# A change to a kernel

A Trainium2 kernel in Tile for eight cores. Each change is traced through the code before it is run; then its result is given, and at the end why.

## The inputs

From the reference program:

~~~python
kernel_name = 'mk_pixart_resid_d1_seqx_r4_3f8715'
~~~

The reference program's inputs, by name, type and shape, before any split over the cores:

~~~text
x: bfloat16 [16, 128, 256]
ctx_1024: bfloat16 [16, 128, 256]
condB_tau: bfloat16 [16]
fside_BxS2_0: bfloat16 [16, 128]
L0_xcond_Wq: bfloat16 [256, 256]
L0_xcond_bq: bfloat16 [256]
L0_xcond_Wk: bfloat16 [256, 256]
L0_xcond_bk: bfloat16 [256]
L0_xcond_Wv: bfloat16 [256, 256]
L0_xcond_bv: bfloat16 [256]
L0_xcond_Wo: bfloat16 [256, 256]
L0_xcond_bo: bfloat16 [256]
L0_ffn_W1: bfloat16 [8, 256, 1024]
L0_ffn_b1: bfloat16 [8, 1024]
L0_ffn_W2: bfloat16 [8, 1024, 256]
L0_ffn_b2: bfloat16 [8, 256]
L0_ffn_Wr: bfloat16 [256, 8]
L0_ffn_br: bfloat16 [8]
~~~

## The kernel

This version passes the check below.

~~~python
import concourse.bass as bass
from concourse import mybir
from concourse.masks import make_identity
BF = mybir.dt.bfloat16
F32 = mybir.dt.float32
AF = mybir.ActivationFunctionType
OP = mybir.AluOpType
AX = mybir.AxisListType
def input_shard_spec():
    c = ("core_a", "core_b", "hbm")
    return {
        "x": (c, None, None),
        "ctx_1024": (c, None, None),
        "condB_tau": (c,),
        "fside_BxS2_0": (c, None),
    }
def kernel(tc, ins, outs):
    nc = tc.nc
    out = outs[0]
    x_d, ctx_d = ins["x"], ins["ctx_1024"]
    with (
        tc.sbuf_pool(name="const", bufs=1) as cp,
        tc.sbuf_pool(name="work", bufs=2) as wp,
        tc.tile_pool(name="ps", bufs=8, space=bass.MemoryType.PSUM) as pp,
    ):
        def psum(shape, dt=F32):
            return pp.tile(shape, dt, name="ps", tag="ps")
        ctx = cp.tile([128, 2, 256], BF, name="ctx")
        x = cp.tile([128, 2, 256], BF, name="x")
        nc.sync.dma_start(out=ctx[:], in_=ctx_d[:, :, :].rearrange("b s d -> s b d"))
        nc.scalar.dma_start(out=x[:], in_=x_d[:, :, :].rearrange("b s d -> s b d"))
        W = {}
        for n, eng in (("k", nc.sync), ("q", nc.scalar), ("v", nc.sync), ("o", nc.scalar)):
            W[n] = cp.tile([128, 2, 256], BF, name="W" + n)
            eng.dma_start(out=W[n][:], in_=ins["L0_xcond_W" + n][:, :].rearrange("(t p) i -> p t i", p=128))
        tau = cp.tile([128, 2], BF, name="tau")
        nc.gpsimd.dma_start(out=tau[:], in_=ins["condB_tau"][:].unsqueeze(0).broadcast_to([128, 2]))
        ident = cp.tile([128, 128], BF, name="ident")
        make_identity(nc, ident[:])
        ones1 = cp.tile([1, 128], BF, name="ones1")
        nc.vector.memset(ones1[:], 1.0)
        aq_l = cp.tile([2, 16, 32], BF, name="aq_l")
        ak_l = cp.tile([2, 16, 32], BF, name="ak_l")
        aq_r = cp.tile([2, 2, 128], BF, name="aq_r")
        ak_r = cp.tile([2, 2, 128], BF, name="ak_r")
        for t in (aq_l, ak_l):
            nc.vector.memset(t[:], 0.0)
            nc.vector.memset(t[:, :, 16:17], 1.0)
            nc.vector.memset(t[0:1, :, 16:17], 0.0)
        nc.vector.memset(ak_l[0:1, :, 17:18], -1.0)
        nc.vector.memset(aq_r[:], 4.0)
        nc.vector.memset(ak_r[:], 4.0)
        nc.gpsimd.dma_start(out=aq_l[0:1, :, 0:16], in_=ins["L0_xcond_bq"][:].rearrange("(o h c) -> o h c", o=1, c=16))
        nc.gpsimd.dma_start(out=ak_l[0:1, :, 0:16], in_=ins["L0_xcond_bk"][:].rearrange("(o h c) -> o h c", o=1, c=16))
        nc.gpsimd.dma_start(out=ak_r[1:2], in_=ins["fside_BxS2_0"][:, :].unsqueeze(0))
        nc.vector.tensor_copy(aq_r[0:1], tau[0:1, :].unsqueeze(2).broadcast_to([1, 2, 128]))
        nc.vector.tensor_scalar(aq_r[:], aq_r[:], 0.25, None, OP.mult)
        nc.vector.tensor_scalar(ak_r[:], ak_r[:], 0.25, None, OP.mult)
        bv = cp.tile([1, 256], BF, name="bv")
        bo = cp.tile([1, 256], BF, name="bo")
        nc.gpsimd.dma_start(out=bv[:], in_=ins["L0_xcond_bv"][:].unsqueeze(0))
        nc.gpsimd.dma_start(out=bo[:], in_=ins["L0_xcond_bo"][:].unsqueeze(0))
        b1r = cp.tile([64, 128], BF, name="b1r")
        nc.gpsimd.dma_start(out=b1r[:], in_=ins["L0_ffn_b1"][:, :].rearrange("e (j p) -> (e j) p", p=128))
        b2 = cp.tile([8, 256], BF, name="b2")
        nc.gpsimd.dma_start(out=b2[:], in_=ins["L0_ffn_b2"][:, :])
        wr = cp.tile([128, 2, 8], BF, name="wr")
        nc.gpsimd.dma_start(out=wr[:], in_=ins["L0_ffn_Wr"][:, :].rearrange("(t p) e -> p t e", p=128))
        br = cp.tile([1, 8], BF, name="br")
        nc.gpsimd.dma_start(out=br[:], in_=ins["L0_ffn_br"][:].unsqueeze(0))
        w1, w2 = [], []
        for e in range(8):
            a = cp.tile([128, 2, 1024], BF, name=f"w1_{e}")
            nc.sync.dma_start(out=a[:], in_=ins["L0_ffn_W1"][e].rearrange("(k p) n -> p k n", p=128))
            w1.append(a)
            b = cp.tile([128, 8, 256], BF, name=f"w2_{e}")
            nc.sync.dma_start(out=b[:], in_=ins["L0_ffn_W2"][e].rearrange("(j p) d -> p j d", p=128))
            w2.append(b)
        mhalf = cp.tile([128, 2], F32, name="mhalf")
        nc.vector.memset(mhalf[:], -0.5)
        def stats(src, b, mv):
            st = wp.tile([128, 6], F32, name="st")
            nc.vector.bn_stats(st[:], src)
            nc.vector.bn_aggr(mv[:, b, :], st[:])
        def rstd_of(mv, rs):
            nc.vector.tensor_scalar(rs[:], mv[:, :, 1], 1e-5, None, OP.add)
            nc.gpsimd.tensor_tensor(rs[:], rs[:], mhalf[:], OP.pow)
        mv1 = cp.tile([128, 2, 2], F32, name="mv1")
        rs1 = cp.tile([128, 2], F32, name="rs1")
        for b in range(2):
            stats(x[:, b, :], b, mv1)
        rstd_of(mv1, rs1)
        rt1 = cp.tile([128, 2], F32, name="rt1")
        nc.vector.scalar_tensor_tensor(rt1[:], rs1[:], 0.25, tau[:], OP.mult, OP.mult)
        xs = cp.tile([128, 2, 256], BF, name="xs")
        for b in range(2):
            nc.vector.tensor_scalar(xs[:, b, :], x[:, b, :], mv1[:, b, 0:1], rt1[:, b : b + 1], OP.subtract, OP.mult)
        def transp(src, dst_fn, eng):
            ps = psum([128, 2, 256], BF)
            for kt in range(2):
                for t in range(2):
                    nc.tensor.transpose(ps[:, kt, t * 128 : (t + 1) * 128], src[:, t, kt * 128 : (kt + 1) * 128], ident[:])
            dst_fn(ps)
        wkT = cp.tile([128, 2, 16, 32], BF, name="wkT")
        wqT = cp.tile([128, 2, 16, 32], BF, name="wqT")
        nc.gpsimd.memset(wkT[:], 0.0)
        nc.gpsimd.memset(wqT[:], 0.0)
        wvT = cp.tile([128, 2, 256], BF, name="wvT")
        woT = cp.tile([128, 2, 256], BF, name="woT")
        ctxT = cp.tile([128, 2, 256], BF, name="ctxT")
        xsT = cp.tile([128, 2, 256], BF, name="xsT")
        def padcopy(dst, eng):
            def f(ps):
                for kt in range(2):
                    eng(out=dst[:, kt, :, 0:16], in_=ps[:, kt, :].rearrange("p (h c) -> p h c", c=16))
            return f
        vcopy = nc.vector.tensor_copy
        acopy = nc.scalar.copy
        transp(ctx, lambda ps: acopy(out=ctxT[:], in_=ps[:]), None)
        transp(W["k"], padcopy(wkT, acopy), None)
        transp(W["q"], padcopy(wqT, acopy), None)
        transp(xs, lambda ps: vcopy(out=xsT[:], in_=ps[:]), None)
        transp(W["v"], lambda ps: acopy(out=wvT[:], in_=ps[:]), None)
        transp(W["o"], lambda ps: acopy(out=woT[:], in_=ps[:]), None)
        qt = cp.tile([128, 4, 256], BF, name="qt")
        kt_ = cp.tile([128, 4, 256], BF, name="kt")
        for dst, wT, src, al, ar, cpy in ((kt_, wkT, ctxT, ak_l, ak_r, vcopy), (qt, wqT, xsT, aq_l, aq_r, acopy)):
            for o2 in range(2):
                ps = psum([128, 2, 256])
                for o in range(2):
                    ot = o2 * 2 + o
                    sl = slice(ot * 4, ot * 4 + 4)
                    nc.tensor.matmul(ps[:, o, :], lhsT=al[:, sl, :], rhs=ar[:], start=True, stop=False)
                    for k in range(2):
                        nc.tensor.matmul(ps[:, o, :], lhsT=wT[:, k, sl, :], rhs=src[:, k, :], start=False, stop=(k == 1))
                cpy(out=dst[:, o2 * 2 : o2 * 2 + 2, :], in_=ps[:])
        va = cp.tile([128, 2, 16, 17], BF, name="va")
        nc.gpsimd.memset(va[:, :, :, 16:17], 1.0)
        for b in range(2):
            ps = psum([128, 16, 16])
            nc.tensor.matmul(ps[:], lhsT=ones1[:], rhs=bv[:], start=True, stop=False)
            for k in range(2):
                nc.tensor.matmul(ps[:], lhsT=ctxT[:, k, b * 128 : b * 128 + 128], rhs=wvT[:, k, :], start=False, stop=(k == 1))
            vcopy(out=va[:, b, :, 0:16], in_=ps[:])
        x2 = cp.tile([128, 2, 256], F32, name="x2")
        msp = cp.tile([128, 2, 4, 4, 32], BF, name="msp")
        nc.gpsimd.memset(msp[:], 0.0)
        for b in range(2):
            tb = slice(b * 128, b * 128 + 128)
            pa = psum([128, 4, 128])
            nc.tensor.matmul(pa[:], lhsT=ident[:], rhs=qt[:, :, tb], start=True, stop=False, skip_group_check=True)
            for j in range(4):
                ps = psum([128, 4, 128])
                r = slice(32 * j, 32 * j + 32)
                for ot in range(4):
                    nc.tensor.matmul(ps[:, ot, :], lhsT=qt[r, ot, tb], rhs=kt_[r, ot, tb], start=True, stop=True)
                with nc.allow_low_precision(reason="row max in bf16"):
                    nc.vector.tensor_reduce(out=msp[:, b, :, j, 17], in_=ps[:], axis=AX.X, op=OP.max)
            for ot in range(4):
                nc.tensor.matmul(pa[:, ot, :], lhsT=msp[:, b, ot], rhs=ident[:], start=False, stop=True, skip_group_check=True)
            qa = wp.tile([128, 4, 128], BF, name="qa")
            acopy(out=qa[:], in_=pa[:])
            po = psum([128, 16, 17])
            for j in range(4):
                ps = psum([128, 4, 128])
                r = slice(32 * j, 32 * j + 32)
                for ot in range(4):
                    nc.tensor.matmul(ps[:, ot, :], lhsT=kt_[r, ot, tb], rhs=qa[r, ot, :], start=True, stop=True)
                pt = wp.tile([128, 4, 128], BF, name="pt", bufs=4)
                nc.scalar.activation(pt[:], ps[:], AF.Exp)
                for ot in range(4):
                    h = ot * 4 + j
                    nc.tensor.matmul(po[:, h, :], lhsT=pt[:, ot, :], rhs=va[:, b, h, :], start=True, stop=True)
            rec = wp.tile([128, 16], F32, name="rec")
            nc.vector.reciprocal(rec[:], po[:, :, 16])
            at = wp.tile([128, 16, 16], BF, name="at")
            nc.vector.tensor_tensor(at[:], po[:, :, 0:16], rec[:].unsqueeze(2).broadcast_to([128, 16, 16]), OP.mult)
            pt_ = psum([128, 2, 128], BF)
            for k in range(2):
                nc.tensor.transpose(pt_[:, k, :], at[:].rearrange("p h c -> p (h c)")[:, k * 128 : k * 128 + 128], ident[:])
            atT = wp.tile([128, 2, 128], BF, name="atT")
            vcopy(out=atT[:], in_=pt_[:])
            pr = psum([128, 256])
            nc.tensor.matmul(pr[:], lhsT=ones1[:], rhs=bo[:], start=True, stop=False)
            for k in range(2):
                nc.tensor.matmul(pr[:], lhsT=atT[:, k, :], rhs=woT[:, k, :], start=False, stop=(k == 1))
            nc.vector.tensor_tensor(x2[:, b, :], pr[:], x[:, b, :], OP.add)
        mv2 = cp.tile([128, 2, 2], F32, name="mv2")
        rs2 = cp.tile([128, 2], F32, name="rs2")
        for b in range(2):
            stats(x2[:, b, :], b, mv2)
        rstd_of(mv2, rs2)
        xl = cp.tile([128, 2, 256], BF, name="xl")
        for b in range(2):
            nc.vector.tensor_scalar(xl[:, b, :], x2[:, b, :], mv2[:, b, 0:1], rs2[:, b : b + 1], OP.subtract, OP.mult)
        xlT = cp.tile([128, 2, 256], BF, name="xlT")
        transp(xl, lambda ps: vcopy(out=xlT[:], in_=ps[:]), None)
        wgt = cp.tile([128, 2, 8], F32, name="wgt")
        wT = cp.tile([8, 256], BF, name="wT")
        wb = cp.tile([128, 2, 8], BF, name="wb")
        for b in range(2):
            pl = psum([128, 8])
            nc.tensor.matmul(pl[:], lhsT=ones1[:], rhs=br[:], start=True, stop=False)
            for k in range(2):
                nc.tensor.matmul(pl[:], lhsT=xlT[:, k, b * 128 : b * 128 + 128], rhs=wr[:, k, :], start=False, stop=(k == 1))
            mx = wp.tile([128, 8], F32, name="mx")
            nc.vector.max(mx[:], pl[:])
            nm = wp.tile([128, 1], F32, name="nm")
            nc.vector.tensor_scalar(nm[:], mx[:, 0:1], -1.0, None, OP.mult)
            ex = wp.tile([128, 8], F32, name="ex")
            nc.scalar.activation(ex[:], pl[:], AF.Exp, bias=nm[:])
            em = wp.tile([128, 8], F32, name="em")
            nc.vector.scalar_tensor_tensor(em[:], pl[:], mx[:, 1:2], ex[:], OP.is_ge, OP.mult)
            sm = wp.tile([128, 1], F32, name="sm")
            nc.vector.reduce_sum(sm[:], em[:], axis=AX.X)
            nc.vector.reciprocal(sm[:], sm[:])
            nc.vector.tensor_scalar(wgt[:, b, :], em[:], sm[:], None, OP.mult)
            vcopy(out=wb[:, b, :], in_=wgt[:, b, :])
        pw = psum([8, 256], BF)
        for b in range(2):
            nc.tensor.transpose(pw[:, b * 128 : b * 128 + 128], wb[:, b, :], ident[:])
        vcopy(out=wT[:], in_=pw[:])
        pb = psum([128, 64], BF)
        nc.tensor.transpose(pb[:], b1r[:], ident[0:64, 0:64])
        b1T = cp.tile([128, 64], F32, name="b1T")
        vcopy(out=b1T[:], in_=pb[:])
        acc = cp.tile([128, 2, 256], F32, name="acc")
        for b in range(2):
            pc = psum([128, 256])
            nc.tensor.matmul(pc[:], lhsT=wT[:, b * 128 : b * 128 + 128], rhs=b2[:], start=True, stop=True)
            nc.vector.tensor_tensor(acc[:, b, :], pc[:], x2[:, b, :], OP.add)
        ob = cp.tile([128, 2, 256], BF, name="ob")
        for e in range(8):
            h = wp.tile([128, 8, 256], BF, name="h")
            for j2 in range(4):
                ps = psum([128, 2, 256])
                for jj in range(2):
                    j = j2 * 2 + jj
                    for k in range(2):
                        nc.tensor.matmul(ps[:, jj, :], lhsT=w1[e][:, k, j * 128 : j * 128 + 128], rhs=xlT[:, k, :], start=(k == 0), stop=(k == 1))
                    nc.scalar.activation(h[:, j, :], ps[:, jj, :], AF.Gelu_apprx_tanh, bias=b1T[:, e * 8 + j : e * 8 + j + 1])
            for b in range(2):
                py = psum([128, 256])
                for j in range(8):
                    nc.tensor.matmul(py[:], lhsT=h[:, j, b * 128 : b * 128 + 128], rhs=w2[e][:, j, :], start=(j == 0), stop=(j == 7))
                dst = ob if e == 7 else acc
                nc.vector.scalar_tensor_tensor(dst[:, b, :], py[:], wgt[:, b, e : e + 1], acc[:, b, :], OP.mult, OP.add)
        every = cp.tile([128, 8, 512], BF, name="every")
        with tc.collective(replica_groups=[list(range(8))], shared_outs=[every[:]], sems=1) as cc:
            (recv,) = cc.sems
            inc = cc.remote_dma_broadcast_einops(every[:], ob[:].rearrange("p b d -> p (b d)"), remote_sem=recv, repeat="R p f -> S p R f")
            cc.wait_inc(recv, 16, acquire=[every[:]])
        nc.sync.dma_start(
            out=out[:, :, :].rearrange("(r b) s d -> s r b d", b=2),
            in_=every[:].rearrange("p r (b d) -> p r b d", b=2),
        )
~~~

## The check

Each version is built for the chip and then run in the instruction-level simulator with its race detector on. The run must end, and the outputs must be finite and agree with the reference within bounds. A version can fail by a data race, a semaphore race, a deadlock, NaN or inf, wrong values, a read of memory that it has not written, or a refusal by the build. The simulator fills memory that was never written with NaN and refuses most reads of bytes that still belong to an earlier tile. Tile gives a tile its slot at its first write; tiles of one tag take their slots in the order in which the code first writes them, while other ready work may be reordered; a deadlock over slots is found when the kernel is built.

## Change 1, to the kernel above

~~~diff
--- before.py
+++ after.py
@@ -3,9 +3,13 @@
 from concourse.masks import make_identity
 BF = mybir.dt.bfloat16
 F32 = mybir.dt.float32
+F16 = mybir.dt.float16
+I32 = mybir.dt.int32
+U32 = mybir.dt.uint32
 AF = mybir.ActivationFunctionType
 OP = mybir.AluOpType
 AX = mybir.AxisListType
+ET = mybir.EngineType
 def input_shard_spec():
     c = ("core_a", "core_b", "hbm")
     return {
@@ -16,241 +20,460 @@
     }
 def kernel(tc, ins, outs):
     nc = tc.nc
-    out = outs[0]
-    x_d, ctx_d = ins["x"], ins["ctx_1024"]
     with (
         tc.sbuf_pool(name="const", bufs=1) as cp,
         tc.sbuf_pool(name="work", bufs=2) as wp,
-        tc.tile_pool(name="ps", bufs=8, space=bass.MemoryType.PSUM) as pp,
+        tc.tile_pool(name="ps", bufs=1, space=bass.MemoryType.PSUM) as pp,
+        tc.manual_schedule(engines={ET.PE, ET.DVE, ET.Activation, ET.Pool, ET.SP}),
     ):
-        def psum(shape, dt=F32):
-            return pp.tile(shape, dt, name="ps", tag="ps")
-        ctx = cp.tile([128, 2, 256], BF, name="ctx")
-        x = cp.tile([128, 2, 256], BF, name="x")
-        nc.sync.dma_start(out=ctx[:], in_=ctx_d[:, :, :].rearrange("b s d -> s b d"))
-        nc.scalar.dma_start(out=x[:], in_=x_d[:, :, :].rearrange("b s d -> s b d"))
-        W = {}
-        for n, eng in (("k", nc.sync), ("q", nc.scalar), ("v", nc.sync), ("o", nc.scalar)):
-            W[n] = cp.tile([128, 2, 256], BF, name="W" + n)
-            eng.dma_start(out=W[n][:], in_=ins["L0_xcond_W" + n][:, :].rearrange("(t p) i -> p t i", p=128))
-        tau = cp.tile([128, 2], BF, name="tau")
-        nc.gpsimd.dma_start(out=tau[:], in_=ins["condB_tau"][:].unsqueeze(0).broadcast_to([128, 2]))
-        ident = cp.tile([128, 128], BF, name="ident")
-        make_identity(nc, ident[:])
-        ones1 = cp.tile([1, 128], BF, name="ones1")
-        nc.vector.memset(ones1[:], 1.0)
-        aq_l = cp.tile([2, 16, 32], BF, name="aq_l")
-        ak_l = cp.tile([2, 16, 32], BF, name="ak_l")
-        aq_r = cp.tile([2, 2, 128], BF, name="aq_r")
-        ak_r = cp.tile([2, 2, 128], BF, name="ak_r")
-        for t in (aq_l, ak_l):
-            nc.vector.memset(t[:], 0.0)
-            nc.vector.memset(t[:, :, 16:17], 1.0)
-            nc.vector.memset(t[0:1, :, 16:17], 0.0)
-        nc.vector.memset(ak_l[0:1, :, 17:18], -1.0)
-        nc.vector.memset(aq_r[:], 4.0)
-        nc.vector.memset(ak_r[:], 4.0)
-        nc.gpsimd.dma_start(out=aq_l[0:1, :, 0:16], in_=ins["L0_xcond_bq"][:].rearrange("(o h c) -> o h c", o=1, c=16))
-        nc.gpsimd.dma_start(out=ak_l[0:1, :, 0:16], in_=ins["L0_xcond_bk"][:].rearrange("(o h c) -> o h c", o=1, c=16))
-        nc.gpsimd.dma_start(out=ak_r[1:2], in_=ins["fside_BxS2_0"][:, :].unsqueeze(0))
-        nc.vector.tensor_copy(aq_r[0:1], tau[0:1, :].unsqueeze(2).broadcast_to([1, 2, 128]))
-        nc.vector.tensor_scalar(aq_r[:], aq_r[:], 0.25, None, OP.mult)
-        nc.vector.tensor_scalar(ak_r[:], ak_r[:], 0.25, None, OP.mult)
-        bv = cp.tile([1, 256], BF, name="bv")
-        bo = cp.tile([1, 256], BF, name="bo")
-        nc.gpsimd.dma_start(out=bv[:], in_=ins["L0_xcond_bv"][:].unsqueeze(0))
-        nc.gpsimd.dma_start(out=bo[:], in_=ins["L0_xcond_bo"][:].unsqueeze(0))
-        b1r = cp.tile([64, 128], BF, name="b1r")
-        nc.gpsimd.dma_start(out=b1r[:], in_=ins["L0_ffn_b1"][:, :].rearrange("e (j p) -> (e j) p", p=128))
-        b2 = cp.tile([8, 256], BF, name="b2")
-        nc.gpsimd.dma_start(out=b2[:], in_=ins["L0_ffn_b2"][:, :])
-        wr = cp.tile([128, 2, 8], BF, name="wr")
-        nc.gpsimd.dma_start(out=wr[:], in_=ins["L0_ffn_Wr"][:, :].rearrange("(t p) e -> p t e", p=128))
-        br = cp.tile([1, 8], BF, name="br")
-        nc.gpsimd.dma_start(out=br[:], in_=ins["L0_ffn_br"][:].unsqueeze(0))
-        w1, w2 = [], []
-        for e in range(8):
-            a = cp.tile([128, 2, 1024], BF, name=f"w1_{e}")
-            nc.sync.dma_start(out=a[:], in_=ins["L0_ffn_W1"][e].rearrange("(k p) n -> p k n", p=128))
-            w1.append(a)
-            b = cp.tile([128, 8, 256], BF, name=f"w2_{e}")
-            nc.sync.dma_start(out=b[:], in_=ins["L0_ffn_W2"][e].rearrange("(j p) d -> p j d", p=128))
-            w2.append(b)
-        mhalf = cp.tile([128, 2], F32, name="mhalf")
-        nc.vector.memset(mhalf[:], -0.5)
-        def stats(src, b, mv):
-            st = wp.tile([128, 6], F32, name="st")
-            nc.vector.bn_stats(st[:], src)
-            nc.vector.bn_aggr(mv[:, b, :], st[:])
-        def rstd_of(mv, rs):
-            nc.vector.tensor_scalar(rs[:], mv[:, :, 1], 1e-5, None, OP.add)
-            nc.gpsimd.tensor_tensor(rs[:], rs[:], mhalf[:], OP.pow)
-        mv1 = cp.tile([128, 2, 2], F32, name="mv1")
-        rs1 = cp.tile([128, 2], F32, name="rs1")
+        body(tc, nc, ins, outs[0], cp, wp, pp)
+def body(tc, nc, ins, out, cp, wp, pp):
+    nbuf = {"A": 2, "B": 4, "C": 2}
+    def psum(tag, shape, dt=F32):
+        return pp.tile(shape, dt, name="ps" + tag, tag=tag, bufs=nbuf[tag])
+    def sb(name, shape, dt=BF):
+        return cp.tile(shape, dt, name=name)
+    vcopy = nc.vector.tensor_copy
+    acopy = nc.scalar.copy
+    mm = nc.tensor.matmul
+    def zero(eng, ap):
+        eng.memset(ap.bitcast(U32), 0)
+    x, ctx = sb("x", [128, 2, 256]), sb("ctx", [128, 2, 256])
+    W = {n: sb("W" + n, [128, 2, 256]) for n in "qkvo"}
+    def loadw(eng, n):
+        eng.dma_start(out=W[n][:], in_=ins["L0_xcond_W" + n][:, :].rearrange("(t p) i -> p t i", p=128))
+    nc.sync.dma_start(out=x[:], in_=ins["x"][:, :, :].rearrange("b s d -> s b d"))
+    nc.scalar.dma_start(out=ctx[:], in_=ins["ctx_1024"][:, :, :].rearrange("b s d -> s b d"))
+    loadw(nc.sync, "k")
+    loadw(nc.scalar, "q")
+    loadw(nc.sync, "v")
+    loadw(nc.scalar, "o")
+    bvb = sb("bvb", [128, 256])
+    nc.sync.dma_start(out=bvb[:], in_=ins["L0_xcond_bv"][:].unsqueeze(0).broadcast_to([128, 256]))
+    nc.scalar.preload_act_table_set("natural_log_exp_and_others")
+    warm = sb("warm", [128, 512])
+    zero(nc.vector, warm[:])
+    ones = sb("ones", [128, 128])
+    nc.vector.memset(ones[:], 1.0)
+    aug = sb("aug", [128, 2, 16, 32])
+    augr = sb("augr", [128, 2, 2, 128])
+    zero(nc.vector, aug[:])
+    nc.vector.memset(aug[0:2, :, :, 16:17], 1.0)
+    nc.vector.memset(aug[0:1, :, :, 16:17], 0.0)
+    zero(nc.vector, augr[:])
+    nc.vector.memset(augr[0:2], 1.0)
+    bop = sb("bop", [128, 256])
+    zero(nc.vector, bop[:])
+    wkT = sb("wkT", [128, 2, 16, 32])
+    wqT = sb("wqT", [128, 2, 16, 32])
+    zero(nc.vector, wkT[:])
+    zero(nc.vector, wqT[:])
+    tau = sb("tau", [128, 2])
+    nc.gpsimd.dma_start(out=tau[:], in_=ins["condB_tau"][:].unsqueeze(0).broadcast_to([128, 2]))
+    ident = sb("ident", [128, 128])
+    nc.gpsimd.affine_select(out=ident[:], in_=ones[:], pattern=[[1, 128]], compare_op=OP.is_equal, fill=0.0, base=0, channel_multiplier=-1)
+    nc.gpsimd.dma_start(out=aug[0:1, 0, :, 0:16], in_=ins["L0_xcond_bq"][:].rearrange("(o h c) -> o h c", o=1, c=16))
+    nc.gpsimd.dma_start(out=aug[0:1, 1, :, 0:16], in_=ins["L0_xcond_bk"][:].rearrange("(o h c) -> o h c", o=1, c=16))
+    dl = sb("dl", [2, 2, 128])
+    zero(nc.vector, dl[:])
+    nc.gpsimd.dma_start(out=dl[1:2], in_=ins["fside_BxS2_0"][:, :].unsqueeze(0))
+    nc.gpsimd.dma_start(out=bop[0:1, :], in_=ins["L0_xcond_bo"][:].unsqueeze(0))
+    wr = sb("wr", [128, 2, 8])
+    nc.gpsimd.dma_start(out=wr[:], in_=ins["L0_ffn_Wr"][:, :].rearrange("(t p) e -> p t e", p=128))
+    brb = sb("brb", [128, 8])
+    nc.gpsimd.dma_start(out=brb[:], in_=ins["L0_ffn_br"][:].unsqueeze(0).broadcast_to([128, 8]))
+    b1r = sb("b1r", [128, 128])
+    zero(nc.gpsimd, b1r[64:128])
+    nc.gpsimd.dma_start(out=b1r[0:64], in_=ins["L0_ffn_b1"][:, :].rearrange("e (j p) -> (e j) p", p=128))
+    b2 = sb("b2", [8, 256])
+    nc.gpsimd.dma_start(out=b2[:], in_=ins["L0_ffn_b2"][:, :])
+    w1, w2 = [], []
+    for e in range(8):
+        a = sb(f"w1_{e}", [128, 2, 1024])
+        nc.sync.dma_start(out=a[:], in_=ins["L0_ffn_W1"][e].rearrange("(k p) n -> p k n", p=128))
+        w1.append(a)
+        b = sb(f"w2_{e}", [128, 8, 256])
+        nc.sync.dma_start(out=b[:], in_=ins["L0_ffn_W2"][e].rearrange("(j p) d -> p j d", p=128))
+        w2.append(b)
+    pw_ = psum("C", [128, 512])
+    for i in range(6):
+        mm(pw_[:], lhsT=warm[:, 0:128], rhs=warm[:], start=True, stop=True)
+    mv1 = sb("mv1", [128, 2, 2], F32)
+    lv1 = sb("lv1", [128, 2], F32)
+    rs1 = sb("rs1", [128, 2], F32)
+    rt1 = sb("rt1", [128, 2], F32)
+    eps = sb("eps", [128, 1], F32)
+    nc.vector.memset(eps[:], 1e-5)
+    xs = sb("xs", [128, 2, 256])
+    for b in range(2):
+        st = wp.tile([128, 6], F32, name="st")
+        nc.vector.bn_stats(st[:], x[:, b, :])
+        nc.vector.bn_aggr(mv1[:, b, :], st[:])
+    nc.scalar.activation(lv1[:], mv1[:, :, 1], AF.Ln, bias=eps[:])
+    nc.scalar.activation(rs1[:], lv1[:], AF.Exp, scale=-0.5)
+    ctxT, xsT = sb("ctxT", [128, 2, 256]), sb("xsT", [128, 2, 256])
+    wvT, woT = sb("wvT", [128, 2, 256]), sb("woT", [128, 2, 256])
+    def transp(src, tag):
+        ps = psum(tag, [128, 2, 256], BF)
+        for kt in range(2):
+            for t in range(2):
+                nc.tensor.transpose(ps[:, kt, t * 128 : (t + 1) * 128], src[:, t, kt * 128 : (kt + 1) * 128], ident[:])
+        return ps
+    def pad(dst, ps, cpy):
+        for kt in range(2):
+            cpy(out=dst[:, kt, :, 0:16], in_=ps[:, kt, :].rearrange("p (h c) -> p h c", c=16))
+    p_ctx = transp(ctx, "A")
+    p_wk = transp(W["k"], "B")
+    p_wq = transp(W["q"], "B")
+    vcopy(out=ctxT[:], in_=p_ctx[:])
+    pad(wkT, p_wk, acopy)
+    nc.vector.scalar_tensor_tensor(rt1[:], rs1[:], 0.25, tau[:], OP.mult, OP.mult)
+    for b in range(2):
+        nc.vector.tensor_scalar(xs[:, b, :], x[:, b, :], mv1[:, b, 0:1], rt1[:, b : b + 1], OP.subtract, OP.mult)
+    pad(wqT, p_wq, acopy)
+    nc.vector.tensor_scalar(augr[0:2, 1], dl[:], 0.25, None, OP.mult)
+    nc.vector.memset(augr[0:1, 1], 1.0)
+    nc.vector.tensor_scalar(augr[0:1, 0], tau[0:1, :].unsqueeze(2).broadcast_to([1, 2, 128]), 0.25, None, OP.mult)
+    qt, kt_ = sb("qt", [128, 4, 256]), sb("kt", [128, 4, 256])
+    def proj(i, wT, src, dst, tags, cpys):
+        for o2 in range(2):
+            ps = psum(tags[o2], [128, 2, 256])
+            for o in range(2):
+                sl = slice((o2 * 2 + o) * 4, (o2 * 2 + o) * 4 + 4)
+                mm(ps[:, o, :], lhsT=aug[:, i, sl, :], rhs=augr[:, i], start=True, stop=False)
+                for k in range(2):
+                    mm(ps[:, o, :], lhsT=wT[:, k, sl, :], rhs=src[:, k, :], start=False, stop=(k == 1))
+            cpys[o2](out=dst[:, o2 * 2 : o2 * 2 + 2, :], in_=ps[:])
+    p_xs = transp(xs, "A")
+    vcopy(out=xsT[:], in_=p_xs[:])
+    proj(1, wkT, ctxT, kt_, "BB", (acopy, vcopy))
+    proj(0, wqT, xsT, qt, "BB", (vcopy, acopy))
+    groups = [(b, j) for b in range(2) for j in range(4)]
+    msp = sb("msp", [128, 2, 4, 4])
+    nones = sb("nones", [128, 128])
+    nc.vector.memset(nones[:], -1.0)
+    S, T, PO, PT = {}, {}, {}, {}
+    va = sb("va", [128, 2, 16, 17])
+    def score(g, tag, l, r, dct):
+        b, j = groups[g]
+        ps = psum(tag, [128, 4, 128])
+        rows = slice(32 * j, 32 * j + 32)
+        tb = slice(b * 128, b * 128 + 128)
+        for o in range(4):
+            mm(ps[:, o, :], lhsT=l[rows, o, tb], rhs=r[rows, o, tb], start=(o == 0), stop=(o == 3), skip_group_check=True)
+        dct[g] = ps
+    def scores(g):
+        score(g, "B", qt, kt_, S)
+    def scoresT(g):
+        score(g, "A", kt_, qt, T)
+    def rowmax(g):
+        b, j = groups[g]
+        with nc.allow_low_precision(reason="row max in bf16"):
+            nc.vector.tensor_reduce(out=msp[:, b, j, :], in_=S[g][:], axis=AX.X, op=OP.max)
+    def submax(g, eng):
+        b, j = groups[g]
+        dg = wp.tile([128, 4, 128], BF, name="dg", bufs=3)
+        eng.tensor_tensor(
+            dg[:], ident[:].unsqueeze(1).broadcast_to([128, 4, 128]),
+            msp[:, b, j, :].unsqueeze(2).broadcast_to([128, 4, 128]), OP.mult)
+        mm(T[g][:], lhsT=nones[:], rhs=dg[:], start=False, stop=True, skip_group_check=True)
+        pt = wp.tile([128, 4, 128], BF, name="pt", bufs=4)
+        nc.scalar.activation(pt[:], T[g][:], AF.Exp)
+        PT[g] = pt
+    def pv(g):
+        b, j = groups[g]
+        if j == 0:
+            PO[b] = psum("C", [128, 16, 17])
+        for o in range(4):
+            h = o * 4 + j
+            mm(PO[b][:, h, :], lhsT=PT[g][:, o, :], rhs=va[:, b, h, :], start=True, stop=True)
+    for g in range(4):
+        scores(g)
+    scoresT(0)
+    scoresT(1)
+    p_wv = transp(W["v"], "C")
+    p_wo = transp(W["o"], "C")
+    acopy(out=wvT[:], in_=p_wv[:])
+    for b in range(2):
+        nc.gpsimd.memset(va[:, b, :, 16:17], 1.0)
+    acopy(out=woT[:], in_=p_wo[:])
+    pvs = []
+    for b in range(2):
+        ps = psum("C", [128, 256])
+        for k in range(2):
+            mm(ps[:], lhsT=ctxT[:, k, b * 128 : b * 128 + 128], rhs=wvT[:, k, :], start=(k == 0), stop=(k == 1))
+        pvs.append(ps)
+    rowmax(0)
+    for b in range(2):
+        nc.vector.tensor_tensor(va[:, b, :, 0:16], pvs[b][:].rearrange("p (h c) -> p h c", c=16), bvb[:].rearrange("p (h c) -> p h c", c=16), OP.add)
+    for g in range(8):
+        if g + 1 < 8:
+            rowmax(g + 1)
+        submax(g, nc.vector if g == 7 else nc.gpsimd)
+        if g >= 1:
+            pv(g - 1)
+        if g + 2 < 8:
+            scoresT(g + 2)
+        if g + 4 < 8:
+            scores(g + 4)
+    pv(7)
+    tri = sb("tri", [128, 128])
+    nc.gpsimd.affine_select(out=tri[:], in_=ones[:], pattern=[[1, 128]], compare_op=OP.is_ge, fill=0.0, base=0, channel_multiplier=-1)
+    iota8 = sb("iota8", [128, 8], F32)
+    nc.gpsimd.iota(iota8[:], pattern=[[1, 8]], base=0, channel_multiplier=0, allow_small_or_imprecise_dtypes=True)
+    iota256 = sb("iota256", [128, 256])
+    nc.gpsimd.iota(iota256[:], pattern=[[1, 256]], base=1, channel_multiplier=0, allow_small_or_imprecise_dtypes=True)
+    iota512 = sb("iota512", [128, 512], F16)
+    nc.gpsimd.iota(iota512[:], pattern=[[1, 512]], base=1, channel_multiplier=0, allow_small_or_imprecise_dtypes=True)
+    row0 = sb("row0", [128, 128])
+    zero(nc.gpsimd, row0[:])
+    nc.gpsimd.memset(row0[0:1], 1.0)
+    o256 = sb("o256", [128, 128])
+    nc.gpsimd.memset(o256[:], 1.0 / 256.0)
+    pm = psum("B", [128, 2, 8])
+    for k in range(2):
+        mm(pm[:, 0, :], lhsT=o256[:], rhs=wr[:, k, :], start=(k == 0), stop=(k == 1))
+    wrc = sb("wrc", [128, 2, 8], F32)
+    pb = psum("B", [128, 2, 8], BF)
+    for k in range(2):
+        nc.tensor.transpose(pb[:, k, :], b2[:, k * 128 : k * 128 + 128], ident[0:8, 0:8])
+    b2T = sb("b2T", [128, 2, 8], F32)
+    x2 = sb("x2", [128, 2, 256], F32)
+    x2T = sb("x2T", [128, 2, 2, 128], F32)
+    mv2 = sb("mv2", [128, 2, 2], F32)
+    lv2 = sb("lv2", [128, 2], F32)
+    rs2 = sb("rs2", [128, 2], F32)
+    xl = sb("xl", [128, 2, 256])
+    lg = sb("lg", [128, 2, 8], F32)
+    mx = sb("mx", [128, 2, 8], F32)
+    ix = sb("ix", [128, 2, 8], U32)
+    AT, PR, PX = {}, {}, {}
+    def norm(b):
+        po = PO[b]
+        rec = wp.tile([128, 16], F32, name="rec")
+        nc.vector.reciprocal(rec[:], po[:, :, 16])
+        at = wp.tile([128, 256], BF, name="at")
+        nc.vector.tensor_tensor(at[:].rearrange("p (h c) -> p h c", c=16), po[:, :, 0:16], rec[:].unsqueeze(2).broadcast_to([128, 16, 16]), OP.mult)
+        pt_ = psum("B", [128, 2, 128], BF)
+        for k in range(2):
+            nc.tensor.transpose(pt_[:, k, :], at[:, k * 128 : k * 128 + 128], ident[:])
+        AT[b] = pt_
+    def outproj0(b):
+        pr = psum("A", [128, 256])
+        mm(pr[:], lhsT=row0[:], rhs=bop[:], start=True, stop=False)
+        mm(pr[:], lhsT=ident[:], rhs=x[:, b, :], start=False, stop=False)
+        PR[b] = pr
+    def outproj1(b):
+        atT = wp.tile([128, 2, 128], BF, name="atT")
+        vcopy(out=atT[:], in_=AT[b][:])
+        pr = PR[b]
+        for k in range(2):
+            mm(pr[:], lhsT=atT[:, k, :], rhs=woT[:, k, :], start=False, stop=(k == 1))
+        px = psum("B", [128, 2, 128])
+        for d in range(2):
+            ds_ = slice(d * 128, d * 128 + 128)
+            mm(px[:, d, :], lhsT=bop[:, ds_], rhs=row0[:], start=True, stop=False)
+            mm(px[:, d, :], lhsT=x[:, b, ds_], rhs=ident[:], start=False, stop=False)
+            for k in range(2):
+                mm(px[:, d, :], lhsT=woT[:, k, ds_], rhs=atT[:, k, :], start=False, stop=(k == 1))
+        PX[b] = px
+        acopy(out=x2T[:, b], in_=px[:])
+        pl = psum("B", [128, 8])
+        for k in range(2):
+            mm(pl[:], lhsT=x2T[:, b, k, :], rhs=wrc[:, k, :], start=(k == 0), stop=(k == 1))
+        st = wp.tile([128, 6], F32, name="st")
+        nc.vector.bn_stats(st[:], pr[:])
+        nc.vector.bn_aggr(mv2[:, b, :], st[:])
+        nc.scalar.activation(lv2[:, b : b + 1], mv2[:, b, 1:2], AF.Ln, bias=eps[:])
+        nc.scalar.activation(rs2[:, b : b + 1], lv2[:, b : b + 1], AF.Exp, scale=-0.5)
+        acopy(out=x2[:, b, :], in_=pr[:])
+        return pl
+    def logits(b, pl):
+        nc.vector.scalar_tensor_tensor(lg[:, b, :], pl[:], rs2[:, b : b + 1], brb[:], OP.mult, OP.add)
+        nc.vector.max(mx[:, b, :], lg[:, b, :])
+        nc.vector.max_index(ix[:, b, :], mx[:, b, :], lg[:, b, :])
+    def ln2(b):
+        nc.vector.tensor_scalar(xl[:, b, :], PR[b][:], mv2[:, b, 0:1], rs2[:, b : b + 1], OP.subtract, OP.mult)
+    outproj0(0)
+    norm(0)
+    outproj0(1)
+    nc.vector.tensor_tensor(wrc[:], wr[:], pm[:, 0:1, :].broadcast_to([128, 2, 8]), OP.subtract)
+    pl0 = outproj1(0)
+    norm(1)
+    pl1 = outproj1(1)
+    logits(0, pl0)
+    ln2(0)
+    vcopy(out=b2T[:], in_=pb[:])
+    logits(1, pl1)
+    ixf = sb("ixf", [128, 2, 2], F32)
+    vcopy(out=ixf[:], in_=ix[:, :, 0:2])
+    hot = sb("hot", [128, 2, 2, 2, 8])
+    io_b = iota8[:].unsqueeze(1).unsqueeze(1).broadcast_to([128, 2, 2, 8])
+    ix_b = ixf[:].unsqueeze(3).broadcast_to([128, 2, 2, 8])
+    nc.vector.tensor_tensor(hot[:, :, :, 0, :], io_b, ix_b, OP.is_equal)
+    nc.vector.tensor_tensor(hot[:, :, :, 1, :], io_b, ix_b, OP.is_gt)
+    hs = sb("hs", [128, 2, 2, 8])
+    nc.vector.tensor_tensor(hs[:], hot[:, :, 0], hot[:, :, 1], OP.add)
+    ln2(1)
+    dd = sb("dd", [128, 2], F32)
+    nc.vector.tensor_tensor(dd[:], mx[:, :, 1], mx[:, :, 0], OP.subtract)
+    ex = sb("ex", [128, 2], F32)
+    nc.scalar.activation(ex[:], dd[:], AF.Exp)
+    junk = sb("junk", [128, 1], F32)
+    nc.scalar.activation(junk[:], eps[:], AF.Gelu_apprx_tanh)
+    pc = psum("B", [128, 4, 16])
+    hs2 = hs[:].rearrange("p b g e -> p b (g e)")
+    mm(pc[:, 2, :], lhsT=ones[:], rhs=hs2[:, 0], start=True, stop=False)
+    mm(pc[:, 2, :], lhsT=ones[:], rhs=hs2[:, 1], start=False, stop=True)
+    mm(pc[:, 0, :], lhsT=tri[:], rhs=hs2[:, 0], start=True, stop=True)
+    mm(pc[:, 1, :], lhsT=tri[:], rhs=hs2[:, 1], start=True, stop=False)
+    mm(pc[:, 1, :], lhsT=ones[:], rhs=hs2[:, 0], start=False, stop=True)
+    ci = sb("ci", [1, 16], I32)
+    nc.vector.tensor_scalar(ci[:, 0:8], pc[0:1, 2, 0:8], 1.0, None, OP.max)
+    vcopy(out=ci[:, 8:16], in_=pc[0:1, 2, 8:16])
+    posm = sb("posm", [128, 2, 8], F32)
+    nc.vector.tensor_tensor(posm[:], pc[:, 0:2, 0:8], hs[:, :, 0, :], OP.mult)
+    offs = sb("offs", [128, 8], F32)
+    vcopy(out=offs[:], in_=pc[:, 2, 8:16])
+    why = "counts and prefix sums of 256 tokens' two experts each"
+    _, cnt = nc.values_load_multi_w_load_instructions(
+        ci[0:1, 0:8], engines=[ET.PE, ET.Activation, ET.DVE], min_val=1, max_val=256, skip_runtime_bounds_check_because=why)
+    _, off = nc.values_load_multi_w_load_instructions(
+        ci[0:1, 8:16], engines=[ET.DVE], min_val=0, max_val=512, skip_runtime_bounds_check_because=why)
+    t1 = [nc.tensor.shape_register(3 * e) for e in range(8)]
+    tb_ = [nc.tensor.shape_register(3 * e + 1) for e in range(8)]
+    t2 = [nc.tensor.shape_register(3 * e + 2) for e in range(8)]
+    a2 = [nc.scalar.shape_register(e) for e in range(8)]
+    v1 = [nc.vector.shape_register(2 * e) for e in range(8)]
+    v2 = [nc.vector.shape_register(2 * e + 1) for e in range(8)]
+    def const_regs(eng, vals):
+        r = {}
+        for v in vals:
+            r[v] = eng.alloc_register(f"c{v}")
+            eng.reg_mov(r[v], v)
+        return r
+    cT = const_regs(nc.tensor, (1, 2, 256))
+    cA = const_regs(nc.scalar, (1, 2, 256))
+    cV = const_regs(nc.vector, (1, 2, 256))
+    def s1(c, n):
+        return [(c[1], n), (c[1], c[1]), (c[1], c[1]), (c[1], c[1])]
+    def s2(c, n):
+        return [(c[1], n), (c[256], c[2]), (c[1], c[1]), (c[1], c[1])]
+    def sbc(c, n):
+        return [(0, n), (c[1], c[2]), (c[1], c[1]), (c[1], c[1])]
+    pgm = sb("pgm", [128, 8, 2, 256])
+    def onehot(e, eng):
         for b in range(2):
-            stats(x[:, b, :], b, mv1)
-        rstd_of(mv1, rs1)
-        rt1 = cp.tile([128, 2], F32, name="rt1")
-        nc.vector.scalar_tensor_tensor(rt1[:], rs1[:], 0.25, tau[:], OP.mult, OP.mult)
-        xs = cp.tile([128, 2, 256], BF, name="xs")
-        for b in range(2):
-            nc.vector.tensor_scalar(xs[:, b, :], x[:, b, :], mv1[:, b, 0:1], rt1[:, b : b + 1], OP.subtract, OP.mult)
-        def transp(src, dst_fn, eng):
-            ps = psum([128, 2, 256], BF)
-            for kt in range(2):
-                for t in range(2):
-                    nc.tensor.transpose(ps[:, kt, t * 128 : (t + 1) * 128], src[:, t, kt * 128 : (kt + 1) * 128], ident[:])
-            dst_fn(ps)
-        wkT = cp.tile([128, 2, 16, 32], BF, name="wkT")
-        wqT = cp.tile([128, 2, 16, 32], BF, name="wqT")
-        nc.gpsimd.memset(wkT[:], 0.0)
-        nc.gpsimd.memset(wqT[:], 0.0)
-        wvT = cp.tile([128, 2, 256], BF, name="wvT")
-        woT = cp.tile([128, 2, 256], BF, name="woT")
-        ctxT = cp.tile([128, 2, 256], BF, name="ctxT")
-        xsT = cp.tile([128, 2, 256], BF, name="xsT")
-        def padcopy(dst, eng):
-            def f(ps):
-                for kt in range(2):
-                    eng(out=dst[:, kt, :, 0:16], in_=ps[:, kt, :].rearrange("p (h c) -> p h c", c=16))
-            return f
-        vcopy = nc.vector.tensor_copy
-        acopy = nc.scalar.copy
-        transp(ctx, lambda ps: acopy(out=ctxT[:], in_=ps[:]), None)
-        transp(W["k"], padcopy(wkT, acopy), None)
-        transp(W["q"], padcopy(wqT, acopy), None)
-        transp(xs, lambda ps: vcopy(out=xsT[:], in_=ps[:]), None)
-        transp(W["v"], lambda ps: acopy(out=wvT[:], in_=ps[:]), None)
-        transp(W["o"], lambda ps: acopy(out=woT[:], in_=ps[:]), None)
-        qt = cp.tile([128, 4, 256], BF, name="qt")
-        kt_ = cp.tile([128, 4, 256], BF, name="kt")
-        for dst, wT, src, al, ar, cpy in ((kt_, wkT, ctxT, ak_l, ak_r, vcopy), (qt, wqT, xsT, aq_l, aq_r, acopy)):
-            for o2 in range(2):
-                ps = psum([128, 2, 256])
-                for o in range(2):
-                    ot = o2 * 2 + o
-                    sl = slice(ot * 4, ot * 4 + 4)
-                    nc.tensor.matmul(ps[:, o, :], lhsT=al[:, sl, :], rhs=ar[:], start=True, stop=False)
-                    for k in range(2):
-                        nc.tensor.matmul(ps[:, o, :], lhsT=wT[:, k, sl, :], rhs=src[:, k, :], start=False, stop=(k == 1))
-                cpy(out=dst[:, o2 * 2 : o2 * 2 + 2, :], in_=ps[:])
-        va = cp.tile([128, 2, 16, 17], BF, name="va")
-        nc.gpsimd.memset(va[:, :, :, 16:17], 1.0)
-        for b in range(2):
-            ps = psum([128, 16, 16])
-            nc.tensor.matmul(ps[:], lhsT=ones1[:], rhs=bv[:], start=True, stop=False)
-            for k in range(2):
-                nc.tensor.matmul(ps[:], lhsT=ctxT[:, k, b * 128 : b * 128 + 128], rhs=wvT[:, k, :], start=False, stop=(k == 1))
-            vcopy(out=va[:, b, :, 0:16], in_=ps[:])
-        x2 = cp.tile([128, 2, 256], F32, name="x2")
-        msp = cp.tile([128, 2, 4, 4, 32], BF, name="msp")
-        nc.gpsimd.memset(msp[:], 0.0)
-        for b in range(2):
-            tb = slice(b * 128, b * 128 + 128)
-            pa = psum([128, 4, 128])
-            nc.tensor.matmul(pa[:], lhsT=ident[:], rhs=qt[:, :, tb], start=True, stop=False, skip_group_check=True)
-            for j in range(4):
-                ps = psum([128, 4, 128])
-                r = slice(32 * j, 32 * j + 32)
-                for ot in range(4):
-                    nc.tensor.matmul(ps[:, ot, :], lhsT=qt[r, ot, tb], rhs=kt_[r, ot, tb], start=True, stop=True)
-                with nc.allow_low_precision(reason="row max in bf16"):
-                    nc.vector.tensor_reduce(out=msp[:, b, :, j, 17], in_=ps[:], axis=AX.X, op=OP.max)
-            for ot in range(4):
-                nc.tensor.matmul(pa[:, ot, :], lhsT=msp[:, b, ot], rhs=ident[:], start=False, stop=True, skip_group_check=True)
-            qa = wp.tile([128, 4, 128], BF, name="qa")
-            acopy(out=qa[:], in_=pa[:])
-            po = psum([128, 16, 17])
-            for j in range(4):
-                ps = psum([128, 4, 128])
-                r = slice(32 * j, 32 * j + 32)
-                for ot in range(4):
-                    nc.tensor.matmul(ps[:, ot, :], lhsT=kt_[r, ot, tb], rhs=qa[r, ot, :], start=True, stop=True)
-                pt = wp.tile([128, 4, 128], BF, name="pt", bufs=4)
-                nc.scalar.activation(pt[:], ps[:], AF.Exp)
-                for ot in range(4):
-                    h = ot * 4 + j
-                    nc.tensor.matmul(po[:, h, :], lhsT=pt[:, ot, :], rhs=va[:, b, h, :], start=True, stop=True)
-            rec = wp.tile([128, 16], F32, name="rec")
-            nc.vector.reciprocal(rec[:], po[:, :, 16])
-            at = wp.tile([128, 16, 16], BF, name="at")
-            nc.vector.tensor_tensor(at[:], po[:, :, 0:16], rec[:].unsqueeze(2).broadcast_to([128, 16, 16]), OP.mult)
-            pt_ = psum([128, 2, 128], BF)
-            for k in range(2):
-                nc.tensor.transpose(pt_[:, k, :], at[:].rearrange("p h c -> p (h c)")[:, k * 128 : k * 128 + 128], ident[:])
-            atT = wp.tile([128, 2, 128], BF, name="atT")
-            vcopy(out=atT[:], in_=pt_[:])
-            pr = psum([128, 256])
-            nc.tensor.matmul(pr[:], lhsT=ones1[:], rhs=bo[:], start=True, stop=False)
-            for k in range(2):
-                nc.tensor.matmul(pr[:], lhsT=atT[:, k, :], rhs=woT[:, k, :], start=False, stop=(k == 1))
-            nc.vector.tensor_tensor(x2[:, b, :], pr[:], x[:, b, :], OP.add)
-        mv2 = cp.tile([128, 2, 2], F32, name="mv2")
-        rs2 = cp.tile([128, 2], F32, name="rs2")
-        for b in range(2):
-            stats(x2[:, b, :], b, mv2)
-        rstd_of(mv2, rs2)
-        xl = cp.tile([128, 2, 256], BF, name="xl")
-        for b in range(2):
-            nc.vector.tensor_scalar(xl[:, b, :], x2[:, b, :], mv2[:, b, 0:1], rs2[:, b : b + 1], OP.subtract, OP.mult)
-        xlT = cp.tile([128, 2, 256], BF, name="xlT")
-        transp(xl, lambda ps: vcopy(out=xlT[:], in_=ps[:]), None)
-        wgt = cp.tile([128, 2, 8], F32, name="wgt")
-        wT = cp.tile([8, 256], BF, name="wT")
-        wb = cp.tile([128, 2, 8], BF, name="wb")
-        for b in range(2):
-            pl = psum([128, 8])
-            nc.tensor.matmul(pl[:], lhsT=ones1[:], rhs=br[:], start=True, stop=False)
-            for k in range(2):
-                nc.tensor.matmul(pl[:], lhsT=xlT[:, k, b * 128 : b * 128 + 128], rhs=wr[:, k, :], start=False, stop=(k == 1))
-            mx = wp.tile([128, 8], F32, name="mx")
-            nc.vector.max(mx[:], pl[:])
-            nm = wp.tile([128, 1], F32, name="nm")
-            nc.vector.tensor_scalar(nm[:], mx[:, 0:1], -1.0, None, OP.mult)
-            ex = wp.tile([128, 8], F32, name="ex")
-            nc.scalar.activation(ex[:], pl[:], AF.Exp, bias=nm[:])
-            em = wp.tile([128, 8], F32, name="em")
-            nc.vector.scalar_tensor_tensor(em[:], pl[:], mx[:, 1:2], ex[:], OP.is_ge, OP.mult)
-            sm = wp.tile([128, 1], F32, name="sm")
-            nc.vector.reduce_sum(sm[:], em[:], axis=AX.X)
-            nc.vector.reciprocal(sm[:], sm[:])
-            nc.vector.tensor_scalar(wgt[:, b, :], em[:], sm[:], None, OP.mult)
-            vcopy(out=wb[:, b, :], in_=wgt[:, b, :])
-        pw = psum([8, 256], BF)
-        for b in range(2):
-            nc.tensor.transpose(pw[:, b * 128 : b * 128 + 128], wb[:, b, :], ident[:])
-        vcopy(out=wT[:], in_=pw[:])
-        pb = psum([128, 64], BF)
-        nc.tensor.transpose(pb[:], b1r[:], ident[0:64, 0:64])
-        b1T = cp.tile([128, 64], F32, name="b1T")
-        vcopy(out=b1T[:], in_=pb[:])
-        acc = cp.tile([128, 2, 256], F32, name="acc")
-        for b in range(2):
-            pc = psum([128, 256])
-            nc.tensor.matmul(pc[:], lhsT=wT[:, b * 128 : b * 128 + 128], rhs=b2[:], start=True, stop=True)
-            nc.vector.tensor_tensor(acc[:, b, :], pc[:], x2[:, b, :], OP.add)
-        ob = cp.tile([128, 2, 256], BF, name="ob")
-        for e in range(8):
-            h = wp.tile([128, 8, 256], BF, name="h")
-            for j2 in range(4):
-                ps = psum([128, 2, 256])
-                for jj in range(2):
-                    j = j2 * 2 + jj
-                    for k in range(2):
-                        nc.tensor.matmul(ps[:, jj, :], lhsT=w1[e][:, k, j * 128 : j * 128 + 128], rhs=xlT[:, k, :], start=(k == 0), stop=(k == 1))
-                    nc.scalar.activation(h[:, j, :], ps[:, jj, :], AF.Gelu_apprx_tanh, bias=b1T[:, e * 8 + j : e * 8 + j + 1])
+            eng.tensor_scalar(pgm[:, e, b, :], iota256[:], posm[:, b, e : e + 1], None, OP.is_equal)
+    yb = [sb(f"yb{i}", [128, 2, 256]) for i in range(2)]
+    for t in yb:
+        zero(nc.gpsimd, t[:])
+    ys = sb("ys", [128, 2, 768])
+    XG, H = {}, {}
+    def gather(e):
+        nc.tensor.move_shape([t1[e], tb_[e], t2[e]], [s1(cT, cnt[e]), sbc(cT, cnt[e]), s2(cT, cnt[e])])
+        nc.vector.move_shape([v1[e], v2[e]], [s1(cV, cnt[e]), s2(cV, cnt[e])])
+        px = psum("A", [128, 2, 256])
+        for k in range(2):
             for b in range(2):
-                py = psum([128, 256])
-                for j in range(8):
-                    nc.tensor.matmul(py[:], lhsT=h[:, j, b * 128 : b * 128 + 128], rhs=w2[e][:, j, :], start=(j == 0), stop=(j == 7))
-                dst = ob if e == 7 else acc
-                nc.vector.scalar_tensor_tensor(dst[:, b, :], py[:], wgt[:, b, e : e + 1], acc[:, b, :], OP.mult, OP.add)
-        every = cp.tile([128, 8, 512], BF, name="every")
-        with tc.collective(replica_groups=[list(range(8))], shared_outs=[every[:]], sems=1) as cc:
-            (recv,) = cc.sems
-            inc = cc.remote_dma_broadcast_einops(every[:], ob[:].rearrange("p b d -> p (b d)"), remote_sem=recv, repeat="R p f -> S p R f")
-            cc.wait_inc(recv, 16, acquire=[every[:]])
-        nc.sync.dma_start(
-            out=out[:, :, :].rearrange("(r b) s d -> s r b d", b=2),
-            in_=every[:].rearrange("p r (b d) -> p r b d", b=2),
-        )
+                mm(px[:, k, :].shape_from_register(t1[e]), lhsT=xl[:, b, k * 128 : k * 128 + 128],
+                   rhs=pgm[:, e, b, :].shape_from_register(t1[e]), start=(b == 0), stop=(b == 1))
+        xg = wp.tile([128, 2, 256], BF, name="xg", bufs=3)
+        vcopy(out=xg[:].shape_from_register(v2[e]), in_=px[:].shape_from_register(v2[e]))
+        XG[e] = xg
+    def mlp1(e):
+        nc.scalar.move_shape([a2[e]], [s2(cA, cnt[e])])
+        h = wp.tile([128, 8, 256], BF, name="h")
+        xg = XG[e]
+        for j2 in range(4):
+            ps = psum("B", [128, 2, 256])
+            c = e * 8 + j2 * 2
+            mm(ps[:].shape_from_register(t2[e]), lhsT=b1r[:],
+               rhs=ident[:, c : c + 2].unsqueeze(2).broadcast_to([128, 2, 256]).shape_from_register(tb_[e]),
+               start=True, stop=False, skip_group_check=True)
+            for jj in range(2):
+                j = j2 * 2 + jj
+                for k in range(2):
+                    mm(ps[:, jj, :].shape_from_register(t1[e]), lhsT=w1[e][:, k, j * 128 : j * 128 + 128],
+                       rhs=xg[:, k, :].shape_from_register(t1[e]), start=False, stop=(k == 1), skip_group_check=True)
+            nc.scalar.activation(h[:, j2 * 2 : j2 * 2 + 2, :].shape_from_register(a2[e]), ps[:].shape_from_register(a2[e]), AF.Gelu_apprx_tanh)
+        H[e] = h
+    def mlp2(e):
+        py = psum("C", [128, 2, 256])
+        h = H[e]
+        for dt in range(2):
+            for j in range(8):
+                mm(py[:, dt, :].shape_from_register(t1[e]), lhsT=w2[e][:, j, dt * 128 : dt * 128 + 128],
+                   rhs=h[:, j, :].shape_from_register(t1[e]), start=(j == 0), stop=(j == 7))
+        for dt in range(2):
+            nc.vector.tensor_scalar(yb[e % 2][:, dt, :].shape_from_register(v1[e]), py[:, dt, :].shape_from_register(v1[e]), b2T[:, dt, e : e + 1], None, OP.add)
+        vcopy(out=ys[:, :, bass.ds(off[e], 256)], in_=yb[e % 2][:])
+    wts = sb("wts", [128, 2, 2], F32)
+    pw = sb("pw", [128, 2, 512])
+    sw = sb("sw", [128, 4, 2, 128])
+    def weights():
+        cpos = sb("cpos", [128, 2, 8], F32)
+        nc.vector.tensor_tensor(cpos[:], pc[:, 0:2, 0:8], offs[:].unsqueeze(1).broadcast_to([128, 2, 8]), OP.add)
+        sp4 = sb("sp4", [128, 2, 2, 8], F32)
+        nc.vector.tensor_tensor(sp4[:], hot[:, :, :, 0, :], cpos[:].unsqueeze(2).broadcast_to([128, 2, 2, 8]), OP.mult)
+        sp = sb("sp", [128, 2, 2], F32)
+        nc.vector.tensor_reduce(out=sp[:], in_=sp4[:], axis=AX.X, op=OP.add)
+        nc.vector.tensor_scalar(dd[:], ex[:], 1.0, None, OP.add)
+        nc.vector.reciprocal(wts[:, :, 0], dd[:])
+        nc.vector.tensor_tensor(wts[:, :, 1], ex[:], wts[:, :, 0], OP.mult)
+        return sp
+    def weighted(b, sp):
+        pa_ = wp.tile([128, 512], BF, name="pwa")
+        pb_ = wp.tile([128, 512], BF, name="pwb")
+        nc.vector.tensor_scalar(pa_[:], iota512[:], sp[:, b, 0:1], wts[:, b, 0:1], OP.is_equal, OP.mult)
+        nc.vector.tensor_scalar(pb_[:], iota512[:], sp[:, b, 1:2], wts[:, b, 1:2], OP.is_equal, OP.mult)
+        nc.vector.tensor_tensor(pw[:, b, :], pa_[:], pb_[:], OP.add)
+    def turn_weights(c2):
+        pt2 = psum("A", [128, 2, 2, 128], BF)
+        for c in range(2):
+            for b in range(2):
+                i = c2 * 2 + c
+                nc.tensor.transpose(pt2[:, c, b, :], pw[:, b, i * 128 : i * 128 + 128], ident[:])
+        vcopy(out=sw[:, c2 * 2 : c2 * 2 + 2], in_=pt2[:])
+    onehot(0, nc.vector)
+    onehot(1, nc.vector)
+    gather(0)
+    sp = weights()
+    gather(1)
+    onehot(2, nc.vector)
+    mlp1(0)
+    for e in range(1, 8):
+        if e < 7:
+            gather(e + 1)
+        mlp1(e)
+        if e + 2 < 8:
+            onehot(e + 2, nc.vector)
+        if e in (2, 3):
+            weighted(e - 2, sp)
+        if e in (5, 6):
+            turn_weights(e - 5)
+        mlp2(e - 1)
+    mlp2(7)
+    yr = sb("yr", [128, 4, 256])
+    for c2 in range(2):
+        pt2 = psum("AB"[c2], [128, 2, 2, 128], BF)
+        for c in range(2):
+            for dt in range(2):
+                i = c2 * 2 + c
+                nc.tensor.transpose(pt2[:, c, dt, :], ys[:, dt, i * 128 : i * 128 + 128], ident[:])
+        (vcopy if c2 else acopy)(out=yr[:, c2 * 2 : c2 * 2 + 2], in_=pt2[:].rearrange("p c t f -> p c (t f)"))
+    ob = sb("ob", [128, 2, 256])
+    for b in range(2):
+        po = psum("C", [128, 256])
+        for c in range(4):
+            mm(po[:], lhsT=sw[:, c, b, :], rhs=yr[:, c, :], start=(c == 0), stop=(c == 3))
+        nc.vector.tensor_tensor(ob[:, b, :], po[:], x2[:, b, :], OP.add)
+    every = sb("every", [128, 8, 512])
+    with tc.collective(replica_groups=[list(range(8))], shared_outs=[every[:]], sems=1) as cc:
+        (recv,) = cc.sems
+        cc.remote_dma_broadcast_einops(every[:], ob[:].rearrange("p b d -> p (b d)"), remote_sem=recv, repeat="R p f -> S p R f")
+        cc.wait_inc(recv, 16, acquire=[every[:]])
+    nc.sync.dma_start(
+        out=out[:, :, :].rearrange("(r b) s d -> s r b d", b=2),
+        in_=every[:].rearrange("p r (b d) -> p r b d", b=2),
+    )
~~~

### Trace

1. The diff in its own order.
   - Header: adds F16, I32, U32 and ET. Scheduling: `manual_schedule` on five engines. PSUM: tags A/B/C with 2, 4 and 2 banks.
   - Loads and constants: `aug`, `augr`, `bop`, `dl`, `b1r` and `bvb`; `ident` by `affine_select`.
   - LN1: rstd through Ln and Exp. Projections use K=128 bias operands.
   - Attention: `scores`, `scoresT`, `rowmax`, `submax`, `pv`.
   - Out-projection: both `x2` and a transposed `x2T`; router logits in fp32.
   - Routing: one-hot, prefix sums, counts into registers.
   - Experts: `gather`, `mlp1`, `mlp2` with shape registers; `ys` written at a dynamic offset; `pw`/`sw` combine; the same broadcast at the end.

2. PSUM total: 2+4+2 = 8 banks. Every tile is at most 2 KiB: [128,2,256] F32 is 2048 bytes, PO is 16·17·4 = 1088. It fits exactly.

3. Does tag C cycle with every engine in program order? `pw_` has no reader, so it is free after six matmuls. `p_wv` and `p_wo` free through the two `acopy` lines. `pvs` takes those slots and is freed by the DVE adds into `va`, issued after `rowmax(0)`. PO[0] is first written in `pv(0)`, at trip g=1, and needs `pvs[0]` freed. DVE reaches that add after `rowmax(0)`, which needs only S[0]. No cycle.

4. Tag A: `p_ctx`, `p_xs`, T0, T1. At trip 0 `scoresT(2)` waits for the Exp of T0, which needs `submax(0)`'s matmul, earlier on PE. At trip 5 T7 waits for T5's Exp in the same way. `outproj0(0)` and `outproj0(1)` then take T6's and T7's slots. `gather(0)` needs PR[0] released by `bn_stats`, `acopy` and `ln2(0)`, all earlier. That closes A.

5. Tag B through attention: `scores(g + 4)` at trip g needs S[g] read; `rowmax(g)` was issued the trip before. Trip 0 needs S0, trip 3 needs S3.

6. Tag B in the tail is tighter: pm, pb, pt0, px0, pl0, pt1, px1, pl1. Can pt1 be stuck behind `pb`, whose reader `vcopy(out=b2T[:], in_=pb[:])` comes after `outproj1(1)` on DVE? `outproj1(1)`'s `atT` copy needs pt1, so a fixed rotation onto pb would be a cycle. Tile allocates from a free pool, however. pl0 takes pm's slot after the `wrc` subtraction. At pt1 the live tiles are pb and pl0; pt0 was freed by the first `atT` copy and px0 by the `x2T` copy. pt1 takes one, px1 the other, and pl1 takes pt1's slot after the second `atT` copy. pc follows once pb and pl0 are read. Closed by the pool, with no slot to spare at pl1 beyond that one.

7. Work tiles: h(e) with two slots needs h(e-2) read by `mlp2(e-2)`, issued in trip e-1. xg has three, pt four with `pv(g-1)` one trip behind, dg three. All releases precede the reuse.

8. Written-bits in T: `start=(o == 0)` clears the whole bank, the next three o's find clear bits and overwrite, and the `nones` matmul then accumulates on set bits. The Trainium skill's PSUM page gives this: bits are cleared over a bank and quadrants, and a matmul without the flag overwrites where clear. The subtraction is −Σp ident[p,f]·msp[p,o] = −msp[f,o], the query's maximum, on the query column. Correct.

9. `mlp1`: the bias matmul starts the bank and writes columns 0..n-1 and 256..256+n-1 by `s2`; its moving operand repeats with step 0, so out is `b1r[c+jj, p]`. The next matmuls add on the same columns. `b1r[64:128]` is zeroed, so K=128 reads no NaN.

10. Projection bias: q has row 0 = 0.25·tau and row 1 = 1; k has row 0 = 1 and row 1 = 0.25·fside. `aug` channel 16 is 0 in row 0 and 1 in row 1; all other partitions of `aug` and `augr` are zero. This matches the old operands; the old channel 17 is replaced by step 8.

11. Router: Σ(x2−μ)·wr equals Σx2·(wr−mean wr); `o256` gives that mean on all partitions. `px` adds bo, xᵀ and the projection, giving x2ᵀ. The logits are therefore right, and more precise than with a bf16 `xl`.

12. Routing arithmetic: `tri` keeps f ≥ p, so the prefix is inclusive, with batch 1 adding batch 0's sums. pc's groups run one after another, so a later start spoils no open sum. `iota256` reaches 256, exact in bf16; `iota512` reaches 512, exact in F16. An unselected token has posm 0, matching nothing in 1..256.

13. Can `ys` be read unwritten? Expert e writes [off, off+256) with off ≤ 512, and 512+256 = 768 is the tile's width. Counts sum to 512 and each is at most 256, so columns 0..511 are covered; writes ascend on DVE, so a later expert overwrites the stale tail. A count of 0 is raised to 1, gathers zeros, and its column is overwritten by the next expert or lies at 512. `yb` is zeroed first, so its tail is finite.

14. Partial tiles: px, xg and h are written and read with the same count through t1, v2 and a2, each e having its own registers. `onehot(e + 2)` precedes `gather(e + 2)` by one trip: gather(2) at e=1 uses `onehot(2)` from before the loop.

15. Engine legality: Pool touches only SBUF; `submax`, the iotas and memsets read no PSUM. DVE instructions take one PSUM tensor each. PSUM writes come from PE alone. ACT and DVE both read PR; Tile orders same-bank accesses of one tensor. The chip limit on shape registers is not stated by the Trainium skill; indices reach 23.

16. Combine: w0 = 1/(1+ex), w1 = ex·w0; `sw` is [pos, c, b, tok], `yr` is [pos, c, d], and four chunks sum 512 positions. `x2` is added once. The collective is unchanged.

17. Nothing followed to a failure. The riskiest access is pt1's slot while pb is unread, closed by the free pool; next is the dynamic `ys` store, closed by the 768 width. Forecast: it passes, with residual doubt over register use and manual scheduling.

Verdict before the run: it passes the check (chance of passing: 77 in 100).

### Result

The version passed the check.

## Why change 1 passed

A near version read memory that it had not written, or went out of bounds:

~~~text
concourse.bass_interp.WorkerFailure: Worker process crashed during simulation: 1 (exit code 1), 2 (exit code 1), 3 (exit code 1), 4 (exit code 1), 5 (exit code 1), 6 (exit code 1), 7 (exit code 1), 8 (exit code 1)
Worker 1 raised RuntimeError: Attempt to read data for sbuf tensor dl_143 (id: 22) accessed memory that's partially uninitialized
(The other workers' errors are in this exception's `raised`, and on stderr.)
~~~

From that version to this one:

~~~diff
--- before.py
+++ after.py
@@ -76,4 +76,5 @@
     nc.gpsimd.dma_start(out=aug[0:1, 1, :, 0:16], in_=ins["L0_xcond_bk"][:].rearrange("(o h c) -> o h c", o=1, c=16))
     dl = sb("dl", [2, 2, 128])
+    zero(nc.vector, dl[:])
     nc.gpsimd.dma_start(out=dl[1:2], in_=ins["fside_BxS2_0"][:, :].unsqueeze(0))
     nc.gpsimd.dma_start(out=bop[0:1, :], in_=ins["L0_xcond_bo"][:].unsqueeze(0))
~~~

`dl` is a [2, 2, 128] tile whose only data load is `nc.gpsimd.dma_start(out=dl[1:2], ...)`, which fills partition 1. Its reader covers both partitions: `nc.vector.tensor_scalar(augr[0:2, 1], dl[:], 0.25, None, OP.mult)`. Partition 0 is therefore read although no DMA ever writes it. The line that keeps this right is `zero(nc.vector, dl[:])`, placed before the DMA, so the DMA overwrites partition 1 and partition 0 holds zeros.

The near version differs by that one line alone. Its message names the tile, `dl_143`, and says the read "accessed memory that's partially uninitialized", which fits one written partition of two. The rule comes from the check: a version can fail by a read of memory that it has not written.

The value read from partition 0 does not matter to the result, because `nc.vector.memset(augr[0:1, 1], 1.0)` then overwrites that row of `augr`. The read itself is still refused. The former kernel scaled `ak_r` in place after `nc.vector.memset(ak_r[:], 4.0)` had written both its partitions, so splitting out a staging tile created the need for a new initialisation.

Other partly written constants have the same cover: `aug`, `augr`, `bop`, `wkT` and `wqT` are zeroed whole, and `b1r[64:128]` is zeroed beside the load of `b1r[0:64]`.

The trace in hindsight. The pass was forecast, but no step traced who writes partition 0 of `dl`. Step 10 gives only the final values, "row 0 = 1 and row 1 = 0.25·fside", and step 17 names "pt1's slot" and the `ys` store as riskiest, so the access that the near run exposes was missed. Step 9 applied the right test to `b1r`, and step 13 to `ys`.

Step 13's "Counts sum to 512" holds for the true counts, before its "A count of 0 is raised to 1"; since `ci[:, 0:8]` is at least 1, the register counts can sum higher, but coverage of columns 0..511 still follows from the 256-wide copies.

Step 6 is false in "no slot to spare at pl1 beyond that one": pl1's first matmul reads the `x2T` copy, which is px1's only reader, so px1's slot is free by then too.

The result settles steps 6 and 17's doubt over slots, the manual schedule and register use for build and simulator; the chip is not run.

To carry over. When a change moves a partly loaded operand into a new staging tile, compare the partitions its load fills with the partitions its reader covers, and find the write for the rest, even if the value read is later overwritten.
